# Renaming the offset of the late head slots and the semaphores that announce the spread softmax factors

A Trainium2 kernel in raw Bass, reviewed for correctness before it was run.

## The reference

~~~python
import numpy as np
import jax
import jax.numpy as jnp
def _softmax(x, axis=-1):
    return jax.nn.softmax(x, axis=axis)
def _gelu(x):
    return jax.nn.gelu(x, approximate=True)
def _silu(x):
    return jax.nn.silu(x)
def _sigmoid(x):
    return jax.nn.sigmoid(x)
def _layernorm(x, axis=-1, eps=1e-05):
    m = jnp.mean(x, axis=axis, keepdims=True)
    v = jnp.var(x, axis=axis, keepdims=True)
    return (x - m) / jnp.sqrt(v + eps)
def _scatter_add(tgt, idx, src, axis=0):
    return tgt.at[idx].add(src)
def _segment_sum(src, seg, n):
    return jax.ops.segment_sum(src, seg, n)
kernel_name = 'mk_perceiver_d1_seqx_r2_84c7b0'
def setup_inputs(seed: int=0):
    np.random.seed(seed)
    _w = jnp.asarray
    def _rec_inputs():
        import jax
        import jax.numpy as jnp
        _rk = jax.random.key(seed)
        x = -0.0002928 + 1 * jax.random.normal(jax.random.fold_in(_rk, 1), (1, 256, 512), jnp.float32)
        _lenS = 256 - jax.random.randint(jax.random.fold_in(_rk, 7), (1,), 0, max(1, 256 // 4) + 1, jnp.int32)
        _lenS2 = 25088 - jax.random.randint(jax.random.fold_in(_rk, 8), (1,), 0, max(1, 25088 // 4) + 1, jnp.int32)
        _ctx_1024P = jax.random.normal(jax.random.fold_in(_rk, 11), (1, 16, 512), jnp.float32)
        _ctx_1024c = jax.random.dirichlet(jax.random.fold_in(_rk, 511), 0.3 * jnp.ones((16,), jnp.float32), (1, 25088))
        _ctx_1024t = jnp.einsum('bsk,bkd->bsd', _ctx_1024c, _ctx_1024P)
        _ctx_1024t = _ctx_1024t * jax.lax.rsqrt(jnp.mean(jnp.square(_ctx_1024t)) + 1e-12) * 0.953939
        ctx_1024 = -1.39393e-06 + 0.999914 * (_ctx_1024t + 0.3 * jax.random.normal(jax.random.fold_in(_rk, 611), (1, 25088, 512), jnp.float32))
        _validS = jnp.arange(256)[None, :] < _lenS[:, None]
        _validS2 = jnp.arange(25088)[None, :] < _lenS2[:, None]
        _causal = jnp.tril(jnp.ones((256, 256), dtype=bool))
        mask_1x1xSxS2_ik0 = jnp.where(jnp.broadcast_to(_validS2[0:1, None, None, :], (1, 1, 256, 25088)), 0, 1).astype(jnp.int32)
        return (x, ctx_1024, mask_1x1xSxS2_ik0)
    x, ctx_1024, mask_1x1xSxS2_ik0 = _rec_inputs()
    def _L0_xattn_setup():
        import jax, jax.numpy as jnp
        import numpy as np
        B, S, D, H = (2, 1024, 512, 16)
        HD = D // H
        key = jax.random.key(seed)
        ks = jax.random.split(key, 12)
        sc = 0.02
        inp = {'q': jax.random.normal(ks[0], (B, S, D), jnp.float32), 'k': jax.random.normal(ks[1], (B, S, D), jnp.float32), 'v': jax.random.normal(ks[2], (B, S, D), jnp.float32), 'mask': jnp.tril(jnp.ones((S, S), jnp.int32))[None, None], 'Wq': jax.random.normal(ks[3], (D, D), jnp.float32) * sc, 'bq': jnp.zeros((D,), jnp.float32), 'Wk': jax.random.normal(ks[4], (D, D), jnp.float32) * sc, 'bk': jnp.zeros((D,), jnp.float32), 'Wv': jax.random.normal(ks[5], (D, D), jnp.float32) * sc, 'bv': jnp.zeros((D,), jnp.float32), 'Wf': jax.random.normal(ks[6], (D, D), jnp.float32) * sc, 'bf': jnp.zeros((D,), jnp.float32)}
        return inp
    _L0_xattn_all = _L0_xattn_setup()
    _L0_xattn_in = {k: v for k, v in _L0_xattn_all.items() if k in ('Wq', 'bq', 'Wk', 'bk', 'Wv', 'bv', 'Wf', 'bf')}
    del _L0_xattn_all
    def _L0_attn_setup():
        import jax, jax.numpy as jnp
        import numpy as np
        D_MODEL = 512
        NHEAD = 16
        HEAD_DIM = D_MODEL // NHEAD
        WINDOW = 128
        BATCH = 2
        SEQ = 2048
        def _sliding_window_attention(q, k, v, window):
            B, H, S, D = q.shape
            W = window
            nc = S // W
            qc = q.reshape(B, H, nc, W, D)
            kb = k.reshape(B, H, nc, W, D)
            vb = v.reshape(B, H, nc, W, D)
            kprev = jnp.pad(kb, ((0, 0), (0, 0), (1, 0), (0, 0), (0, 0)))[:, :, :-1]
            vprev = jnp.pad(vb, ((0, 0), (0, 0), (1, 0), (0, 0), (0, 0)))[:, :, :-1]
            k2 = jnp.concatenate([kprev, kb], axis=3)
            v2 = jnp.concatenate([vprev, vb], axis=3)
            scores = jnp.einsum('bhcid,bhcjd->bhcij', qc, k2) / jnp.sqrt(jnp.asarray(D, dtype=q.dtype))
            i = jnp.arange(W)[:, None]
            j = jnp.arange(2 * W)[None, :]
            band = (j >= i + 1) & (j <= i + W)
            c = jnp.arange(nc)[:, None, None]
            valid = band[None] & ((c > 0) | (j[None] >= W))
            neg_inf = jnp.asarray(-jnp.inf, dtype=scores.dtype)
            scores = jnp.where(valid[None, None], scores, neg_inf)
            attn = jax.nn.softmax(scores, axis=-1)
            out = jnp.einsum('bhcij,bhcjd->bhcid', attn, v2)
            return out.reshape(B, H, S, D)
        key = jax.random.key(seed)
        kx, kq, kk, kv, ko = jax.random.split(key, 5)
        scale = 0.02
        return {'x': jax.random.normal(kx, (BATCH, SEQ, D_MODEL), dtype=jnp.float32), 'Wq': jax.random.normal(kq, (D_MODEL, D_MODEL), dtype=jnp.float32) * scale, 'Wk': jax.random.normal(kk, (D_MODEL, D_MODEL), dtype=jnp.float32) * scale, 'Wv': jax.random.normal(kv, (D_MODEL, D_MODEL), dtype=jnp.float32) * scale, 'Wo': jax.random.normal(ko, (D_MODEL, D_MODEL), dtype=jnp.float32) * scale}
    _L0_attn_all = _L0_attn_setup()
    _L0_attn_in = {k: v for k, v in _L0_attn_all.items() if k in ('Wq', 'Wk', 'Wv', 'Wo')}
    del _L0_attn_all
    def _L0_ffn_setup():
        import jax, jax.numpy as jnp
        import numpy as np
        E = 8
        K = 2
        B, S, H = (4, 1024, 512)
        key = jax.random.key(seed)
        k1, k2, k3 = jax.random.split(key, 3)
        hidden_states = jax.random.normal(k1, (B, S, H), dtype=jnp.float32)
        weight = jax.random.normal(k2, (E, H, H), dtype=jnp.float32) * 0.02
        bias = jnp.zeros((E, H), dtype=jnp.float32)
        router_weight = jax.random.normal(k3, (E, H), dtype=jnp.float32) * 0.01
        router_bias = jnp.zeros((E,), dtype=jnp.float32)
        return {'hidden_states': hidden_states, 'weight': weight, 'bias': bias, 'router_weight': router_weight, 'router_bias': router_bias}
    _L0_ffn_all = _L0_ffn_setup()
    _L0_ffn_in = {k: v for k, v in _L0_ffn_all.items() if k in ('weight', 'bias', 'router_weight', 'router_bias')}
    del _L0_ffn_all
    return {'x': x, 'ctx_1024': ctx_1024, 'mask_1x1xSxS2_ik0': mask_1x1xSxS2_ik0, 'L0_xattn_Wq': _L0_xattn_in['Wq'], 'L0_xattn_bq': _L0_xattn_in['bq'], 'L0_xattn_Wk': _L0_xattn_in['Wk'], 'L0_xattn_bk': _L0_xattn_in['bk'], 'L0_xattn_Wv': _L0_xattn_in['Wv'], 'L0_xattn_bv': _L0_xattn_in['bv'], 'L0_xattn_Wf': _L0_xattn_in['Wf'], 'L0_xattn_bf': _L0_xattn_in['bf'], 'L0_attn_Wq': _L0_attn_in['Wq'], 'L0_attn_Wk': _L0_attn_in['Wk'], 'L0_attn_Wv': _L0_attn_in['Wv'], 'L0_attn_Wo': _L0_attn_in['Wo'], 'L0_ffn_weight': _L0_ffn_in['weight'], 'L0_ffn_bias': _L0_ffn_in['bias'], 'L0_ffn_router_weight': _L0_ffn_in['router_weight'], 'L0_ffn_router_bias': _L0_ffn_in['router_bias']}
def reference(x, ctx_1024, mask_1x1xSxS2_ik0, L0_xattn_Wq, L0_xattn_bq, L0_xattn_Wk, L0_xattn_bk, L0_xattn_Wv, L0_xattn_bv, L0_xattn_Wf, L0_xattn_bf, L0_attn_Wq, L0_attn_Wk, L0_attn_Wv, L0_attn_Wo, L0_ffn_weight, L0_ffn_bias, L0_ffn_router_weight, L0_ffn_router_bias):
    import jax
    import jax.numpy as jnp
    def _L0_xattn_ref(q, k, v, mask, Wq, bq, Wk, bk, Wv, bv, Wf, bf):
        import jax, jax.numpy as jnp
        import numpy as np
        B, S, D, H = (2, 1024, 512, 16)
        HD = D // H
        b = q.shape[0]
        qh = (q @ Wq.T + bq).reshape(b, -1, H, HD).transpose(0, 2, 1, 3)
        kh = (k @ Wk.T + bk).reshape(b, -1, H, HD).transpose(0, 2, 1, 3)
        vh = (v @ Wv.T + bv).reshape(b, -1, H, HD).transpose(0, 2, 1, 3)
        scores = jnp.einsum('bhqd,bhkd->bhqk', qh, kh) / jnp.sqrt(jnp.float32(HD))
        scores = jnp.where(mask == 0, jnp.float32(-1000000000.0), scores)
        attn = jax.nn.softmax(scores, axis=-1)
        x = jnp.einsum('bhqk,bhkd->bhqd', attn, vh)
        x = x.transpose(0, 2, 1, 3).reshape(b, -1, D)
        return x @ Wf.T + bf
    def _L0_attn_ref(x, Wq, Wk, Wv, Wo):
        import jax, jax.numpy as jnp
        import numpy as np
        D_MODEL = 512
        NHEAD = 16
        HEAD_DIM = D_MODEL // NHEAD
        WINDOW = 128
        BATCH = 2
        SEQ = 2048
        def _sliding_window_attention(q, k, v, window):
            B, H, S, D = q.shape
            W = window
            nc = S // W
            qc = q.reshape(B, H, nc, W, D)
            kb = k.reshape(B, H, nc, W, D)
            vb = v.reshape(B, H, nc, W, D)
            kprev = jnp.pad(kb, ((0, 0), (0, 0), (1, 0), (0, 0), (0, 0)))[:, :, :-1]
            vprev = jnp.pad(vb, ((0, 0), (0, 0), (1, 0), (0, 0), (0, 0)))[:, :, :-1]
            k2 = jnp.concatenate([kprev, kb], axis=3)
            v2 = jnp.concatenate([vprev, vb], axis=3)
            scores = jnp.einsum('bhcid,bhcjd->bhcij', qc, k2) / jnp.sqrt(jnp.asarray(D, dtype=q.dtype))
            i = jnp.arange(W)[:, None]
            j = jnp.arange(2 * W)[None, :]
            band = (j >= i + 1) & (j <= i + W)
            c = jnp.arange(nc)[:, None, None]
            valid = band[None] & ((c > 0) | (j[None] >= W))
            neg_inf = jnp.asarray(-jnp.inf, dtype=scores.dtype)
            scores = jnp.where(valid[None, None], scores, neg_inf)
            attn = jax.nn.softmax(scores, axis=-1)
            out = jnp.einsum('bhcij,bhcjd->bhcid', attn, v2)
            return out.reshape(B, H, S, D)
        B, S, E = x.shape
        q = (x @ Wq.T).reshape(B, S, NHEAD, HEAD_DIM).transpose(0, 2, 1, 3)
        k = (x @ Wk.T).reshape(B, S, NHEAD, HEAD_DIM).transpose(0, 2, 1, 3)
        v = (x @ Wv.T).reshape(B, S, NHEAD, HEAD_DIM).transpose(0, 2, 1, 3)
        attn_out = _sliding_window_attention(q, k, v, WINDOW)
        attn_out = attn_out.transpose(0, 2, 1, 3).reshape(B, S, E)
        return attn_out @ Wo.T
    def _L0_ffn_ref(hidden_states, weight, bias, router_weight, router_bias):
        import jax, jax.numpy as jnp
        import numpy as np
        E = 8
        K = 2
        B, S, H = (4, 1024, 512)
        b, s, h = hidden_states.shape
        flat = hidden_states.reshape(b * s, h)
        logits = flat @ router_weight.T + router_bias
        scores = jax.nn.softmax(logits, axis=-1)
        _, topk_idx = jax.lax.top_k(scores, K)
        y = jnp.einsum('th,ehk->tek', flat, weight) + bias[None]
        sel = jnp.take_along_axis(y, topk_idx[:, :, None], axis=1)
        out = sel.sum(axis=1).reshape(b, s, h)
        return out
    x = x + _L0_xattn_ref(_layernorm(x, axis=-1), ctx_1024, ctx_1024, mask_1x1xSxS2_ik0, L0_xattn_Wq, L0_xattn_bq, L0_xattn_Wk, L0_xattn_bk, L0_xattn_Wv, L0_xattn_bv, L0_xattn_Wf, L0_xattn_bf)
    x = x + _L0_attn_ref(_layernorm(x, axis=-1), L0_attn_Wq, L0_attn_Wk, L0_attn_Wv, L0_attn_Wo)
    x = x + _L0_ffn_ref(_layernorm(x, axis=-1), L0_ffn_weight, L0_ffn_bias, L0_ffn_router_weight, L0_ffn_router_bias)
    return x
_drawn_inputs = setup_inputs
def setup_inputs(seed=0):
    import zlib
    import numpy as np
    out = dict(_drawn_inputs(seed))
    spreads = {'L0_xattn_bq': (0.0, 0.1),
     'L0_xattn_bk': (0.0, 0.1),
     'L0_xattn_bv': (0.0, 0.1),
     'L0_xattn_bf': (0.0, 0.1),
     'L0_ffn_bias': (0.0, 0.1),
     'L0_ffn_router_bias': (0.0, 0.1)}
    factors = {}
    for name, (base, spread) in spreads.items():
        noise = np.random.default_rng([zlib.crc32(name.encode()), seed]).standard_normal(out[name].shape)
        drawn = base * np.exp(spread * noise) if base else spread * noise
        out[name] = jnp.asarray(drawn.astype(out[name].dtype))
    for name, factor in factors.items():
        out[name] = (out[name] * factor).astype(out[name].dtype)
    return out
~~~

## The kernel before

This version passed the check below.

Parts that the change does not touch are left out, as marked.

~~~python
from contextlib import ExitStack
import concourse.bass as bass
from concourse import mybir
F32 = mybir.dt.float32
BF16 = mybir.dt.bfloat16
I32 = mybir.dt.int32
ALU = mybir.AluOpType
ACT = mybir.ActivationFunctionType
AX = mybir.AxisListType
P = 128
BANK = 512
HEAD_DIM = 32
LN_EPS = 1e-5
MASKED = -1e30
LOWEST = -3e38
TOP_K = 2
def build_perceiver(nc, x, ctx, mask, wq, bq, wk, bk, wv, bv, wf, bf, awq, awk, awv, awo,
                    ffn_w, ffn_b, router_w, router_b, out):
    _, S, D = x.shape
    KEYS = ctx.shape[1]
    E = ffn_w.shape[0]
    H = D // HEAD_DIM
    SCALE = float(HEAD_DIM) ** -0.5
    QT = S // P
    C = D // P
    HG = P // HEAD_DIM
    CHUNK = BANK
    KT = CHUNK // P
    NCHUNK = KEYS // CHUNK
    GROUP = 7
    NGROUP = NCHUNK // GROUP
    PIECE = GROUP * CHUNK
    ACT_CHUNKS = 3
    assert QT == 2 and C == 4 and NGROUP * GROUP == NCHUNK and NCHUNK * CHUNK == KEYS and E == 8
    weights = [wq, wk, wv, awq, awk, awv, wf, awo]
    WQ, WK, WV, AWQ, AWK, AWV, WF, AWO = range(8)
    SLOT = {WQ: 0, WF: 1, AWO: 0}
    PAIR = {WK: 0, WV: 1, AWQ: 2, AWK: 3, AWV: 4}
    NSTAGE = 3
    EARLY_SCANS = {WV: 0}
    NEARLY = len(EARLY_SCANS)
    SCAN_AFTER = (-1, 3, 8)
    WEIGH_AFTER = ((7, 8, 8, 9), (10, 11, 12, 12), (14, 15, 16, 16), (18, 18, 18, 18))
    TURNED = 8
    mask_q = mask.rearrange("a b (t p) k -> p (a b t) k", p=P)
    ctx_k = ctx.rearrange("a k d -> (a k) d")
    with ExitStack() as es:
        def sb(name, shape, dt=F32):
            return es.enter_context(nc.sbuf_tensor(name, shape, dt))
        def sem(name):
            return es.enter_context(nc.semaphore(name))
        def pair(name, shape):
            return sb(name + "_high", shape, BF16), sb(name + "_low", shape, BF16)
        ident = sb("ident", [P, P])
        ones_row = sb("ones_row", [1, P])
        bit_weight = sb("bit_weight", [1, GROUP])
        window = sb("window", [P, 2 * P])
        lower = sb("lower", [P, E, E])
        stage = sb("stage", [P, NSTAGE, C, D])
        wT = sb("wT", [P, 2, C, D])
        wT_high, wT_low = pair("wT", [P, 5, C, D])
        q2_pad = sb("q2_pad", [P, H, S])
        scan_flat = q2_pad[:, :, :].rearrange("p h q -> p (h q)")[:, 0:QT * PIECE // 2]
        scan = scan_flat.bitcast(BF16).rearrange("p (t k) -> p t k", t=QT)
        scan_pairs = scan_flat.bitcast(I32).rearrange("p (t k) -> p t k", t=QT)
        pT_all = sb("pT_all", [P, TURNED * KT * S])
        pT = pT_all[:, :].rearrange("p (b k q) -> p b k q", b=TURNED, k=KT)
        pT2 = pT_all[:, 0:H * 3 * P].rearrange("p (h k) -> p h k", h=H)
        probs_all = sb("probs_all", [P, 3 * QT * CHUNK])
        probs = probs_all[:, :].rearrange("p (b t k) -> p b t k", b=3, t=QT)
        probs2 = probs_all[:, 0:3 * 3 * P].rearrange("p (b k) -> p b k", b=3)
        LATE_PT = 6 * KT * S
        q_full = probs_all[:, 0:C * S].rearrange("p (g q) -> p g q", g=C)
        q_high = pT_all[:, LATE_PT:LATE_PT + C * S // 2].bitcast(BF16).rearrange("p (g q) -> p g q", g=C)
        q_low = pT_all[:, LATE_PT + C * S // 2:LATE_PT + C * S].bitcast(BF16).rearrange("p (g q) -> p g q", g=C)
        q_stack = sb("q_stack", [P, H, S], BF16)
        stage_flat = stage[:, :, :, :].rearrange("p b c d -> p (b c d)")
        k_stack = stage_flat[:, 0:H * CHUNK // 2].bitcast(BF16)\
            .rearrange("p (h k) -> p h k", h=H)
        q_pad = stage_flat[:, 0:HG * S].bitcast(BF16).rearrange("p (j i q) -> p j i q", j=HG, i=2)
        ctx_in = stage_flat[:, H * CHUNK // 2:].rearrange("p (t d) -> p t d", t=KT)
        ctxT_high, ctxT_low = pair("ctxT", [P, C, CHUNK])
        kT_all = sb("kT_all", [P, 2, C * CHUNK // 2])
        kT_high = kT_all[:, 0, :].bitcast(BF16).rearrange("p (c k) -> p c k", c=C)
        kT_low = kT_all[:, 1, :].bitcast(BF16).rearrange("p (c k) -> p c k", c=C)
        k2T = kT_all[:, 0, :].rearrange("p (c k) -> p c k", c=C)
        v = sb("v", [P, KT, D])
        mask_in = sb("mask_in", [P, QT, CHUNK], I32)
        mask_add = sb("mask_add", [P, QT, CHUNK])
        oT = sb("oT", [P, C, S])
        res = sb("res", [P, QT, D])
        xn = mask_add
        xT = sb("xT", [P, C, S])
        xT_high = xT[:, 0:2, :].rearrange("p c s -> p (c s)").bitcast(BF16).rearrange("p (c s) -> p c s", c=C)
        xT_low = xT[:, 2:4, :].rearrange("p c s -> p (c s)").bitcast(BF16).rearrange("p (c s) -> p c s", c=C)
        ln_stats = sb("ln_stats", [P, QT, 6])
        ln_mv = sb("ln_mv", [P, QT, 2])
        ln_rstd = sb("ln_rstd", [P, QT, 1])
        bias_rows = sb("bias_rows", [3 * C, P])
        bias_cols = sb("bias_cols", [P, 3, C])
# ... lines 101 to 122 left out
        m_diff = sb("m_diff", [P, QT, H])
        alpha = sb("alpha", [P, QT, H])
        chunk_sum = sb("chunk_sum", [P, QT, H])
        row_sum = sb("row_sum", [P, QT, H])
        row_inv = sb("row_inv", [P, QT, H])
        logit = sb("logit", [P, QT, E])
        r_max = sb("r_max", [P, QT, 1])
# ... lines 130 to 137 left out
        ps = [es.enter_context(nc.psum_tensor(f"bank{i}", [P, BANK], F32)) for i in range(8)]
# ... lines 139 to 155 left out
        tile_full = sem("tile_full")
        tile_act = sem("tile_act")
        tile_dve = sem("tile_dve")
        scan_act = sem("scan_act")
        scan_dve = sem("scan_dve")
        q_full_ready = sem("q_full_ready")
        q_high_ready = sem("q_high_ready")
        q_low_ready = sem("q_low_ready")
        size_used = sem("size_used")
        first_word_ready = sem("first_word_ready")
        rest_words_ready = sem("rest_words_ready")
        zeros_ready = sem("zeros_ready")
        ctx_turned = sem("ctx_turned")
        mask_used = sem("mask_used")
        ring_full = sem("ring_full")
        ring_act = sem("ring_act")
        ring_dve = sem("ring_dve")
        neg_ready = sem("neg_ready")
        probs_ready = sem("probs_ready")
        pT_full = sem("pT_full")
        pT_act = sem("pT_act")
        pT_dve = sem("pT_dve")
        pv_full = sem("pv_full")
        diff_ready = sem("diff_ready")
        alpha_ready = sem("alpha_ready")
        alphaT_full = sem("alphaT_full")
        fold_step = sem("fold_step")
        neg2_ready = sem("neg2_ready")
        probs2_ready = sem("probs2_ready")
        pT2_full = sem("pT2_full")
        pT2_taken = sem("pT2_taken")
        pv2_full = sem("pv2_full")
        inv_ready = sem("inv_ready")
        wideT_full = sem("wideT_full")
        oT_ready = sem("oT_ready")
        proj_full = sem("proj_full")
        logits_full = sem("logits_full")
        shift_ready = sem("shift_ready")
        exp_ready = sem("exp_ready")
        chosen_ready = sem("chosen_ready")
        chosenT_full = sem("chosenT_full")
        chosenT_ready = sem("chosenT_ready")
        bias_full = sem("bias_full")
        y_full = sem("y_full")
        y_taken = sem("y_taken")
        out_ready = sem("out_ready")
        setup_tiles = [("x", 0), ("x", 1), ("small", 0)]
        setup_tiles += [("w", (WQ, o)) for o in range(C)] + [("q", g) for g in range(C)]
        for w in range(1, 8):
            setup_tiles += [("w", (w, o)) for o in range(C)]
        def taker(n, kind, a):
            if kind in ("q", "small"):
                return "dve"
            if kind == "w" and a[0] in PAIR:
                return "both"
            return "dve" if n % 2 else "act"
        takers = [taker(n, kind, a) for n, (kind, a) in enumerate(setup_tiles)]
        NSETUP = len(setup_tiles)
        w_tile = {a: n for n, (kind, a) in enumerate(setup_tiles) if kind == "w"}
        q_tile = [n for n, (kind, _) in enumerate(setup_tiles) if kind == "q"]
        LATE = NSETUP
        takers += ["both"] * QT + ["act", "dve"] * (C + QT // 2) + ["dve"] * H + ["act", "dve"]
        NLATE = len(takers) - LATE
        RING = 4
# ... lines 220 to 225 left out
        BETWEEN = {0: ("k", 2, 6), 1: ("v", 0, 7), 2: ("v", 1, 6), 3: ("k", 3, 7), 4: ("v", 2, 6), 5: ("v", 3, 7)}
        BANK_OF = {("k", 0): 2, ("k", 1): 3}
        BANK_OF.update({(kind, n): b for kind, n, b in BETWEEN.values()})
        tensor_order = [("ctx", k) for k in range(KT)] + [("k", 0), ("k", 1)]
        vector_order = list(tensor_order)
        for h in range(H):
# ... lines 232 to 243 left out
        RING_ACT = sum(1 for tile in tensor_order if act_takes(tile))
        RING_DVE = sum(1 for tile in tensor_order if dve_takes(tile))
        NFULL = len(tensor_order) - KT
        NSTACK = 4 * HG
        FOLD = 9
# ... lines 249 to 256 left out
        ONE = 1
        NCONST = 4 + 1 + GROUP + 3
# ... lines 259 to 296 left out
        def _(sp):
            def load_weight(w):
                sp.dma_start(stage[:, w % NSTAGE, :, :], weights[w].rearrange("(o p) c -> p o c", p=P))\
                    .then_inc(stage_loaded[w % NSTAGE], 16)
            def load_expert(e):
                n = 8 + e
                sp.dma_start(stage[:, n % NSTAGE, :, :], ffn_w[e].rearrange("(c p) k -> p c k", p=P))\
                    .then_inc(stage_loaded[n % NSTAGE], 16)
            sp.dma_start(res[:, :, :], x.rearrange("a (t p) d -> p (a t) d", p=P)).then_inc(x_loaded, 16)
            for w in range(8):
                if w >= NSTAGE:
                    sp.wait_ge(tile_full, w_tile[(w - NSTAGE, C - 1)] + 1)
                load_weight(w)
            assert AWV % NSTAGE == 2
            def load_chunk(c, d, scanned):
                first = sp.snap(c * CHUNK)
                sp.wait_ge(tile_full, w_tile[(AWV, C - 1)] + 1)
                sp.wait_ge(mask_used, ONE + d)
                sp.wait_ge(ctx_turned, ONE + d * KT)
                sp.dma_start(ctx_in, ctx_k[bass.ds(first, CHUNK), :]
                             .rearrange("(t p) d -> p t d", p=P)).then_inc(ctx_loaded, 16)
                sp.dma_start(mask_in[:, :, :], mask_q[:, :, bass.ds(first, CHUNK)])\
                    .then_inc(mask_loaded, 16)
                stacked = k_stack.rearrange("p (g j) k -> p g j k", j=HG)
                for i, (low_g, high_g) in enumerate(((1, 2), (2, 4))):
                    for part, kT_part in enumerate((kT_high, kT_low)):
                        if i == part == 0:
                            sp.wait_ge(ring_full, ONE + d * NFULL)
                        sp.wait_ge(*(by_act, by_dve)[part](("k", high_g - 1), d))
                        for j in range(HG):
                            for slot in (2 * part, 2 * part + 1):
                                sp.dma_start(stacked[slot * HEAD_DIM:(slot + 1) * HEAD_DIM, low_g:high_g, j, :],
                                             kT_part[j * HEAD_DIM:(j + 1) * HEAD_DIM, low_g:high_g, :])\
                                    .then_inc(k_stacked[i], 16)
            open_chunks(sp, load_chunk)
            sp.wait_ge(wideT_full, 2)
            for e in range(E):
                if e >= NSTAGE:
                    sp.wait_ge(y_full, QT * (e - NSTAGE + 1))
                load_expert(e)
            out_q = out.rearrange("a (t p) d -> p (a t) d", p=P)
            for t in range(QT):
                sp.wait_ge(out_ready, t + 1)
                sp.dma_start(out_q[:, t, :], res[:, t, :]).then_inc(out_stored, 16)
            sp.wait_ge(out_stored, 16 * QT)
        @block.gpsimd
        def _(pool):
            def load_group(g):
                first = (NGROUP - 1 - g) * PIECE
                for t in range(QT):
                    pool.dma_start(scan[:, t, :], mask_q[:, t, first:first + PIECE]).then_inc(scan_loaded, 16)
            pool.sem_inc(size_used, ONE)
            nc.gpsimd.memset(ident[:, :], 0.0).then_inc(pool_step, 1)
            nc.gpsimd.memset(window[:, :], 0.0).then_inc(pool_step, 1)
            nc.gpsimd.memset(lower[:, :, :], 1.0).then_inc(pool_step, 1)
            nc.gpsimd.memset(bits[:, :], 0.0).then_inc(pool_step, 1)
            nc.gpsimd.memset(open_count[:, :, :], 0.0).then_inc(pool_step, 1)
            nc.gpsimd.memset(word_of[:, :], 0.0).then_inc(pool_step, 1)
            nc.gpsimd.memset(any_left[:, :], 0.0).then_inc(pool_step, 1)
            pool.wait_ge(pool_step, 7)
            nc.gpsimd.affine_select(out=ident[:, :], in_=ident[:, :], compare_op=ALU.not_equal, fill=1.0,
# ... lines 358 to 379 left out
            for g in range(NGROUP):
# ... lines 381 to 396 left out
                if g == 0:
# ... lines 398 to 405 left out
                    for j in range(HG):
                        for slot in range(4):
                            pool.dma_start(stacked_q[slot * HEAD_DIM:(slot + 1) * HEAD_DIM, :, j, :],
                                           (q_high, q_low)[slot % 2][j * HEAD_DIM:(j + 1) * HEAD_DIM, :, :])\
                                .then_inc(q_stacked, 16)
                else:
# ... lines 412 to 431 left out
        def _(pe):
            def spread(a, half_full):
                for g in range(C):
                    for t in range(QT):
# ... lines 436 to 492 left out
            def chunk(c, d, scanned):
# ... lines 494 to 496 left out
                def project_v(k, b):
                    products(b[:, :], lambda i, cc: ctxT_parts[i][:, cc, k * P:(k + 1) * P],
                             lambda i, cc: wT_parts[i][:, PAIR[WV], cc, :]).then_inc(ring_full, 1)
                for k in range(KT):
                    if k == 0:
                        pe.wait_ge(ring_dve, ONE + d * RING_DVE)
# ... lines 503 to 505 left out
                    last.then_inc(ctx_turned, 1)
                pe.wait_ge(*taken_in(("ctx", KT - 1), d))
                for g in range(2):
                    project_k(g, ps[BANK_OF[("k", g)]])
# ... lines 510 to 529 left out
                            for n, (q_part, kT_part) in enumerate(((0, kT_high), (1, kT_high), (0, kT_low))):
                                last = nc.tensor.matmul(ps[t][:, :], q_pad[:, h, q_part, t * P:(t + 1) * P],
                                                        kT_part[:, 0, :], start=(n == 0), stop=(n == 2))
                        else:
                            last = nc.tensor.matmul(ps[t][:, :], q_stack[:, h, t * P:(t + 1) * P], k_stack[:, h, :],
                                                    start=True, stop=True)
                        last.then_inc(ring_full, 1)
                def turn_probs(h):
                    for t in range(QT):
                        m = QT * h + t
                        pe.wait_ge(probs_ready, d * QT * H + m + 1)
                        if h >= 2:
                            pe.wait_ge(pT_act if t == 0 else pT_dve, d * H + h - 1)
                        elif h == 0:
                            pe.wait_ge(*taken_in(("k", t), d))
                        b = ps[2 + m % 4]
                        for k in range(KT):
                            last = transpose(b[:, k * P:(k + 1) * P], probs[:, h % 3, t, k * P:(k + 1) * P])
                        last.then_inc(pT_full, 1)
                def weigh_values(g, k):
                    if k == 0:
                        pe.wait_ge(pT_act, d * H + HG * (g + 1))
                        pe.wait_ge(pT_dve, d * H + HG * (g + 1))
                    if g == C - 1 and k == 0:
                        pe.wait_ge(alpha_ready, d + 1)
                        spread(alpha, alphaT_full)
                    if g == k == 0:
                        pe.wait_ge(*taken_in(("v", KT - 2), d))
                        pe.wait_ge(*taken_in(("v", KT - 1), d))
                    b = ps[6 + g // 2]
                    for j in range(HG):
                        h = HG * g + j
                        rows = slice(j * HEAD_DIM, (j + 1) * HEAD_DIM)
                        last = nc.tensor.matmul(b[rows, (g % 2) * S:(g % 2 + 1) * S],
                                                v[:, k, h * HEAD_DIM:(h + 1) * HEAD_DIM],
                                                pT[:, h % TURNED, k, :], start=(k == 0), stop=(k == KT - 1),
                                                tile_position=(0, j * HEAD_DIM))
                    if k == KT - 1:
                        last.then_inc(pv_full, 1)
                for i in range(H + 3):
                    if i < H:
                        scores(i)
                    if i in BETWEEN:
                        project_between(i)
                    if 2 <= i < H + 2:
                        turn_probs(i - 2)
                    for g, steps in enumerate(WEIGH_AFTER):
                        for k in range(KT):
                            if steps[k] == i:
                                weigh_values(g, k)
            open_chunks(pe, chunk)
            def project(w, n, bias_row=None):
                if bias_row is not None:
                    for t in range(QT):
                        nc.tensor.matmul(ps[t][:, :], ones_row[:, :], bias_row[:, :], start=True, stop=False)
                for t in range(QT):
                    for g in range(C):
                        if t == 0 and g % 2 == 0:
                            pe.wait_ge(oT_ready, 2 * (n - 1) + g // 2 + 1)
                        last = nc.tensor.matmul(ps[t][:, :], oT[:, g, t * P:(t + 1) * P], wT[:, SLOT[w], g, :],
                                                start=(g == 0 and bias_row is None), stop=(g == C - 1))
                    last.then_inc(proj_full, 1)
            pe.wait_ge(inv_ready, 1)
            spread(row_inv, wideT_full)
            project(WF, 1, bf_row)
            def late(n):
                if n >= RING:
                    pe.wait_ge(*taken(LATE + n - RING))
                return ps[n % RING]
            def late_wait(n):
                pe.wait_ge(*taken(LATE + n))
            for t in range(QT):
                b = late(t)
                pe.wait_ge(norm_ready, QT + t + 1)
                for c in range(C):
                    last = transpose(b[:, c * P:(c + 1) * P], xn[:, t, c * P:(c + 1) * P])
                last.then_inc(tile_full, 1)
            late_wait(0)
            late_wait(1)
            for i, w in enumerate((AWQ, AWK)):
                for g in range(C):
                    b = late(QT + C * i + g)
                    products(b[:, 0:S], lambda i, c: wT_parts[i][:, PAIR[w], c, g * P:(g + 1) * P],
                             lambda i, c: xT_parts[i][:, c, :]).then_inc(tile_full, 1)
            for t in range(QT):
                b = late(QT + 2 * C + t)
                products(b[:, :], lambda i, c: xT_parts[i][:, c, t * P:(t + 1) * P],
                         lambda i, c: wT_parts[i][:, PAIR[AWV], c, :]).then_inc(tile_full, 1)
            def scores2(h):
# ... lines 619 to 634 left out
            def weigh_values2(g):
                pe.wait_ge(pT2_taken, HG * (g + 1))
                if g == 0:
                    late_wait(QT + 2 * C)
                    late_wait(QT + 2 * C + 1)
                b = ps[6 + g // 2]
                at = (g % 2) * S
                for k, vt, col, first, final in ((0, 0, 0, True, True), (1, 0, P, True, False),
                                                 (2, 1, P, False, True)):
                    for j in range(HG):
                        h = HG * g + j
                        rows = slice(j * HEAD_DIM, (j + 1) * HEAD_DIM)
                        last = nc.tensor.matmul(b[rows, at + col:at + col + P],
                                                v[:, vt, h * HEAD_DIM:(h + 1) * HEAD_DIM],
                                                pT2[:, h, k * P:(k + 1) * P], start=first, stop=final,
                                                tile_position=(0, j * HEAD_DIM))
                last.then_inc(pv2_full, 1)
            for i in range(H + 3):
                if i < H:
                    scores2(i)
                if 2 <= i < H + 2:
                    turn_probs2(i - 2)
                if i >= 6 and (i - 6) % HG == 0:
                    weigh_values2((i - 6) // HG)
            pe.wait_ge(inv_ready, 2)
            spread(row_inv, wideT_full)
            project(AWO, 2)
            for t in range(QT):
                pe.wait_ge(norm_ready, 2 * QT + t + 1)
                for c in range(C):
                    last = transpose(ps[2 + t][:, c * P:(c + 1) * P], xn[:, t, c * P:(c + 1) * P])
                last.then_inc(tile_full, 1)
            pe.wait_ge(*taken(LATE + NLATE - 2))
            pe.wait_ge(*taken(LATE + NLATE - 1))
            for t in range(QT):
                nc.tensor.matmul(ps[4][:, t * E:(t + 1) * E], ones_row[:, :], rb_row[:, :], start=True, stop=False)
                for c in range(C):
                    last = nc.tensor.matmul(ps[4][:, t * E:(t + 1) * E], xT[:, c, t * P:(t + 1) * P],
                                            rwT[:, c, :], start=False, stop=(c == C - 1))
            last.then_inc(logits_full, 1)
            def expert(n):
                e, t = n // QT, n % QT
                pe.wait_ge(stage_loaded[(8 + e) % NSTAGE], 16 * ((8 + e) // NSTAGE + 1))
                if n >= 4:
                    pe.wait_ge(y_taken, n - 3)
                b = ps[n % 4]
                for c in range(C):
                    last = nc.tensor.matmul(b[:, :], xT[:, c, t * P:(t + 1) * P], stage[:, (8 + e) % NSTAGE, c, :],
                                            start=(c == 0), stop=(c == C - 1))
                last.then_inc(y_full, 1)
            for n in range(4):
# ... lines 686 to 697 left out
        def _(act):
# ... lines 699 to 740 left out
            for w in range(8):
# ... lines 742 to 744 left out
                if w == WQ:
                    act.wait_ge(q_full_ready, 1)
                    nc.scalar.activation(q_high, q_full, ACT.Copy).then_inc(q_high_ready, 1)
                if w in EARLY_SCANS:
                    scan_group(EARLY_SCANS[w])
            act.wait_ge(pad_cleared, 1)
            act.wait_ge(q_low_ready, 1)
            for j in range(HG):
                rows = slice(j * HEAD_DIM, (j + 1) * HEAD_DIM)
                nc.scalar.activation(q_pad[rows, j, 0, :], q_high[rows, 0, :], ACT.Copy).then_inc(q_padded, 1)
            def chunk(c, d, scanned):
                for n in range(KT):
                    act.wait_ge(ctx_turned, ONE + d * KT + n + 1)
                    nc.scalar.activation(ctxT_high[:, :, n * P:(n + 1) * P],
                                         ps[n][:, :].rearrange("p (c k) -> p c k", c=C), ACT.Copy)\
# ... lines 760 to 773 left out
                for i in range(H + 2):
# ... lines 775 to 782 left out
                    if i == H:
                        act.wait_ge(diff_ready, d + 1)
                        nc.scalar.activation(alpha[:, :, :], m_diff[:, :, :], ACT.Exp).then_inc(alpha_ready, 1)
                    if i >= 2:
                        h = i - 2
# ... lines 788 to 790 left out
                        nc.scalar.activation(pT[:, h % TURNED, :, 0:P],
                                             ps[2 + QT * h % 4][:, :].rearrange("p (k q) -> p k q", k=KT),
                                             ACT.Copy).then_inc(pT_act, 1)
                    if i in SCAN_AFTER:
# ... lines 795 to 836 left out
        def _(dve):
# ... lines 838 to 896 left out
            for w in range(8):
# ... lines 898 to 900 left out
                if w == WQ:
# ... lines 902 to 905 left out
                    dve.wait_ge(q_high_ready, 1)
                    nc.vector.tensor_tensor(q_low, q_full, q_high, ALU.subtract).then_inc(q_low_ready, 1)
                if w in EARLY_SCANS:
                    scan_group(EARLY_SCANS[w])
            dve.wait_ge(pad_cleared, 1)
            dve.wait_ge(q_low_ready, 1)
            for j in range(HG):
                rows = slice(j * HEAD_DIM, (j + 1) * HEAD_DIM)
                nc.vector.tensor_copy(q_pad[rows, j, 1, :], q_low[rows, 0, :]).then_inc(q_padded, 1)
            def chunk(c, d, scanned):
                fold = [0]
                def fold_link(ins):
                    fold[0] += 1
                    ins.then_inc(fold_step, 1)
                    dve.wait_ge(fold_step, ONE + d * FOLD + fold[0])
                for n in range(KT):
                    dve.wait_ge(ring_act, d * RING_ACT + n + 1)
                    nc.vector.tensor_tensor(ctxT_low[:, :, n * P:(n + 1) * P],
# ... lines 924 to 943 left out
                for i in range(H + 2):
# ... lines 945 to 956 left out
                        nc.vector.tensor_scalar(m_neg[:, :, i:i + 1], m_new[:, :, i:i + 1], -1.0, None, ALU.mult)\
                            .then_inc(neg_ready, 1)
                        if i - 1 in BETWEEN:
                            take(*BETWEEN[i - 1][:2])
                    if i == H - 1:
                        fold_link(nc.vector.tensor_tensor(m_diff[:, :, :], m_run[:, :, :], m_new[:, :, :],
                                                          ALU.subtract))
                        dve.sem_inc(diff_ready, 1)
                    if i >= 2:
                        h = i - 2
                        dve.wait_ge(pT_full, ONE + d * QT * H + QT * h + 2)
                        if h >= TURNED:
                            dve.wait_ge(pv_full, d * C + (h - TURNED) // HG + 1)
                        nc.vector.tensor_copy(pT[:, h % TURNED, :, P:2 * P],
                                              ps[2 + (QT * h + 1) % 4][:, :]
                                              .rearrange("p (k q) -> p k q", k=KT)).then_inc(pT_dve, 1)
                    if i in SCAN_AFTER:
                        scan_one(dve, scan_group, scanned)
                dve.wait_ge(probs_ready, (d + 1) * QT * H)
                dve.wait_ge(alpha_ready, d + 1)
                fold_link(nc.vector.tensor_tensor(row_sum[:, :, :], row_sum[:, :, :], alpha[:, :, :], ALU.mult))
                fold_link(nc.vector.tensor_tensor(row_sum[:, :, :], row_sum[:, :, :], chunk_sum[:, :, :], ALU.add))
                fold_link(nc.vector.tensor_copy(m_run[:, :, :], m_new[:, :, :]))
                halves = [oT[:, 2 * b:2 * b + 2, :].rearrange("p g q -> p (g q)") for b in range(2)]
                for b, half in enumerate(halves):
                    dve.wait_ge(alphaT_full, d * 2 + b + 1)
                    fold_link(nc.vector.tensor_tensor(half, half, ps[4 + b][:, :], ALU.mult))
                for b, half in enumerate(halves):
                    dve.wait_ge(pv_full, d * C + 2 * (b + 1))
                    fold_link(nc.vector.tensor_tensor(half, half, ps[6 + b][:, :], ALU.add))
                assert fold[0] == FOLD
            open_chunks(dve, chunk, scan_group)
            def invert_sums():
                nc.vector.reciprocal(row_inv[:, :, :], row_sum[:, :, :]).then_inc(inv_ready, 1)
            invert_sums()
            for b in range(2):
                dve.wait_ge(wideT_full, b + 1)
                half = oT[:, 2 * b:2 * b + 2, :].rearrange("p g q -> p (g q)")
                link(nc.vector.tensor_tensor(half, half, ps[4 + b][:, :], ALU.mult))
                for g in (2 * b, 2 * b + 1):
                    link(nc.vector.tensor_scalar(oT[:, g, :], oT[:, g, :], bias_cols[:, 2, g:g + 1], None, ALU.add))
                dve.sem_inc(oT_ready, 1)
            def add_projection(n):
                for t in range(QT):
                    dve.wait_ge(proj_full, QT * n + t + 1)
                    link(nc.vector.tensor_tensor(res[:, t, :], res[:, t, :], ps[t][:, :], ALU.add))
            add_projection(0)
            layer_norm()
            def late_wait(n):
                dve.wait_ge(tile_full, LATE + n + 1)
                return ps[n % RING]
            for t in range(QT):
                b = late_wait(t)
                dve.wait_ge(tile_act, act_took(LATE + t))
                nc.vector.tensor_tensor(xT_low[:, :, t * P:(t + 1) * P], b[:, :].rearrange("p (c q) -> p c q", c=C),
                                        xT_high[:, :, t * P:(t + 1) * P], ALU.subtract).then_inc(tile_dve, 1)
            dve.wait_ge(zeros_ready, 1)
            for g in (1, 3):
                b = late_wait(QT + g)
                for j in range(HG):
                    rows = slice(j * HEAD_DIM, (j + 1) * HEAD_DIM)
                    last = nc.vector.tensor_scalar(q2_pad[rows, HG * g + j, :], b[rows, 0:S], SCALE, None, ALU.mult)
# ... lines 1019 to 1022 left out
            b = late_wait(QT + 2 * C + 1)
            nc.vector.tensor_copy(v[:, 1, :], b[:, :]).then_inc(tile_dve, 1)
            for i in range(H + 2):
                if i < H:
                    b = late_wait(2 * QT + 2 * C + i)
                    if i >= 3:
                        dve.wait_ge(pT2_full, i - 2)
                    p2 = probs2[:, i % 3, :]
                    nc.vector.tensor_tensor_reduce(p2[:, 0:P], b[:, 0:P], window[:, P:], 1.0, LOWEST,
                                                   ALU.add, ALU.max, m_new[:, 0, i:i + 1])
                    nc.vector.tensor_tensor_reduce(p2[:, P:], b[:, P:3 * P], window[:, :], 1.0, LOWEST,
                                                   ALU.add, ALU.max, m_new[:, 1, i:i + 1]).then_inc(tile_dve, 1)
                    dve.wait_ge(*taken(LATE + 2 * QT + 2 * C + i))
                    nc.vector.tensor_scalar(m_neg[:, :, i:i + 1], m_new[:, :, i:i + 1], -1.0, None, ALU.mult)\
                        .then_inc(neg2_ready, 1)
                if i >= 2:
                    h = i - 2
                    dve.wait_ge(pT2_full, h + 1)
                    nc.vector.tensor_copy(pT2[:, h, :], ps[4 + h % 2][:, 0:3 * P]).then_inc(pT2_taken, 1)
            dve.wait_ge(probs2_ready, H)
            invert_sums()
            for g in range(2):
                dve.wait_ge(pv2_full, 2 * g + 2)
                half = oT[:, 2 * g:2 * g + 2, :].rearrange("p g q -> p (g q)")
                link(nc.vector.tensor_copy(half, ps[6 + g][:, :]))
                dve.wait_ge(wideT_full, 2 + g + 1)
                link(nc.vector.tensor_tensor(half, half, ps[4 + g][:, :], ALU.mult))
                dve.sem_inc(oT_ready, 1)
            add_projection(1)
            layer_norm()
            dve.wait_ge(tile_full, LATE + NLATE)
            nc.vector.tensor_copy(xT[:, :, P:2 * P], ps[3][:, :].rearrange("p (c q) -> p c q", c=C))\
                .then_inc(tile_dve, 1)
            dve.wait_ge(logits_full, 1)
            logits = ps[4][:, 0:QT * E].rearrange("p (t e) -> p t e", t=QT)
            link(nc.vector.tensor_reduce(r_max[:, :, :], logits, AX.X, ALU.max))
            link(nc.vector.tensor_tensor(logit[:, :, :], logits, r_max[:, :, :].broadcast_to([P, QT, E]),
                                         ALU.subtract))
            dve.sem_inc(shift_ready, 1)
            dve.wait_ge(exp_ready, 1)
            link(nc.vector.tensor_reduce(r_sum[:, :, :], score[:, :, :], AX.X, ALU.add))
            link(nc.vector.reciprocal(r_inv[:, :, :], r_sum[:, :, :]))
            link(nc.vector.tensor_tensor(score[:, :, :], score[:, :, :], r_inv[:, :, :].broadcast_to([P, QT, E]),
                                         ALU.mult))
            for t in range(QT):
                other = score[:, t, :].unsqueeze(1).broadcast_to([P, E, E])
                own = score[:, t, :].unsqueeze(2).broadcast_to([P, E, E])
                nc.vector.tensor_tensor(above[:, t, :, :], other, own, ALU.is_gt)
                link(nc.vector.tensor_tensor(tied[:, t, :, :], other, own, ALU.is_equal))
                link(nc.vector.tensor_tensor(tied[:, t, :, :], tied[:, t, :, :], lower[:, :, :], ALU.mult))
                link(nc.vector.tensor_tensor(above[:, t, :, :], above[:, t, :, :], tied[:, t, :, :], ALU.add))
# ... lines 1074 to 1090 left out
_INS = ['x', 'ctx_1024', 'mask_1x1xSxS2_ik0', 'L0_xattn_Wq', 'L0_xattn_bq', 'L0_xattn_Wk', 'L0_xattn_bk',
        'L0_xattn_Wv', 'L0_xattn_bv', 'L0_xattn_Wf', 'L0_xattn_bf', 'L0_attn_Wq', 'L0_attn_Wk', 'L0_attn_Wv',
        'L0_attn_Wo', 'L0_ffn_weight', 'L0_ffn_bias', 'L0_ffn_router_weight', 'L0_ffn_router_bias']
def kernel(**inputs):
# ... lines 1095 to 1099 left out
    for name in _INS:
        a = np.ascontiguousarray(inputs[name])
        arrays[f"in_{name}"] = a
        args.append(nc.dram_tensor(f"in_{name}", a.shape, mybir.dt.from_np(a.dtype), kind="ExternalInput").ap())
    out = nc.dram_tensor("out_x", inputs['x'].shape, F32, kind="ExternalOutput").ap()
# ... lines 1105 to 1108 left out
~~~

## The change

The change gives three names a clearer meaning. The offset into `pT_all` where the split queries live becomes `LATE_HEADS`. The semaphore for the spread rescale factor becomes `alpha_spread`, and the one for the spread inverse row sums becomes `inv_spread`. Layout, instruction order and all semaphore counts are meant to stay as they were.

~~~diff
--- before.py
+++ after.py
@@ -68,12 +68,12 @@
         pT2 = pT_all[:, 0:H * 3 * P].rearrange("p (h k) -> p h k", h=H)
         probs_all = sb("probs_all", [P, 3 * QT * CHUNK])
         probs = probs_all[:, :].rearrange("p (b t k) -> p b t k", b=3, t=QT)
         probs2 = probs_all[:, 0:3 * 3 * P].rearrange("p (b k) -> p b k", b=3)
-        LATE_PT = 6 * KT * S
+        LATE_HEADS = 6 * KT * S
         q_full = probs_all[:, 0:C * S].rearrange("p (g q) -> p g q", g=C)
-        q_high = pT_all[:, LATE_PT:LATE_PT + C * S // 2].bitcast(BF16).rearrange("p (g q) -> p g q", g=C)
-        q_low = pT_all[:, LATE_PT + C * S // 2:LATE_PT + C * S].bitcast(BF16).rearrange("p (g q) -> p g q", g=C)
+        q_high = pT_all[:, LATE_HEADS:LATE_HEADS + C * S // 2].bitcast(BF16).rearrange("p (g q) -> p g q", g=C)
+        q_low = pT_all[:, LATE_HEADS + C * S // 2:LATE_HEADS + C * S].bitcast(BF16).rearrange("p (g q) -> p g q", g=C)
         q_stack = sb("q_stack", [P, H, S], BF16)
         stage_flat = stage[:, :, :, :].rearrange("p b c d -> p (b c d)")
         k_stack = stage_flat[:, 0:H * CHUNK // 2].bitcast(BF16)\
             .rearrange("p (h k) -> p h k", h=H)
@@ -177,17 +177,17 @@
         pT_dve = sem("pT_dve")
         pv_full = sem("pv_full")
         diff_ready = sem("diff_ready")
         alpha_ready = sem("alpha_ready")
-        alphaT_full = sem("alphaT_full")
+        alpha_spread = sem("alpha_spread")
         fold_step = sem("fold_step")
         neg2_ready = sem("neg2_ready")
         probs2_ready = sem("probs2_ready")
         pT2_full = sem("pT2_full")
         pT2_taken = sem("pT2_taken")
         pv2_full = sem("pv2_full")
         inv_ready = sem("inv_ready")
-        wideT_full = sem("wideT_full")
+        inv_spread = sem("inv_spread")
         oT_ready = sem("oT_ready")
         proj_full = sem("proj_full")
         logits_full = sem("logits_full")
         shift_ready = sem("shift_ready")
@@ -328,9 +328,9 @@
                                 sp.dma_start(stacked[slot * HEAD_DIM:(slot + 1) * HEAD_DIM, low_g:high_g, j, :],
                                              kT_part[j * HEAD_DIM:(j + 1) * HEAD_DIM, low_g:high_g, :])\
                                     .then_inc(k_stacked[i], 16)
             open_chunks(sp, load_chunk)
-            sp.wait_ge(wideT_full, 2)
+            sp.wait_ge(inv_spread, 2)
             for e in range(E):
                 if e >= NSTAGE:
                     sp.wait_ge(y_full, QT * (e - NSTAGE + 1))
                 load_expert(e)
@@ -551,9 +551,9 @@
                         pe.wait_ge(pT_act, d * H + HG * (g + 1))
                         pe.wait_ge(pT_dve, d * H + HG * (g + 1))
                     if g == C - 1 and k == 0:
                         pe.wait_ge(alpha_ready, d + 1)
-                        spread(alpha, alphaT_full)
+                        spread(alpha, alpha_spread)
                     if g == k == 0:
                         pe.wait_ge(*taken_in(("v", KT - 2), d))
                         pe.wait_ge(*taken_in(("v", KT - 1), d))
                     b = ps[6 + g // 2]
@@ -589,9 +589,9 @@
                         last = nc.tensor.matmul(ps[t][:, :], oT[:, g, t * P:(t + 1) * P], wT[:, SLOT[w], g, :],
                                                 start=(g == 0 and bias_row is None), stop=(g == C - 1))
                     last.then_inc(proj_full, 1)
             pe.wait_ge(inv_ready, 1)
-            spread(row_inv, wideT_full)
+            spread(row_inv, inv_spread)
             project(WF, 1, bf_row)
             def late(n):
                 if n >= RING:
                     pe.wait_ge(*taken(LATE + n - RING))
@@ -656,9 +656,9 @@
                     turn_probs2(i - 2)
                 if i >= 6 and (i - 6) % HG == 0:
                     weigh_values2((i - 6) // HG)
             pe.wait_ge(inv_ready, 2)
-            spread(row_inv, wideT_full)
+            spread(row_inv, inv_spread)
             project(AWO, 2)
             for t in range(QT):
                 pe.wait_ge(norm_ready, 2 * QT + t + 1)
                 for c in range(C):
@@ -978,9 +978,9 @@
                 fold_link(nc.vector.tensor_tensor(row_sum[:, :, :], row_sum[:, :, :], chunk_sum[:, :, :], ALU.add))
                 fold_link(nc.vector.tensor_copy(m_run[:, :, :], m_new[:, :, :]))
                 halves = [oT[:, 2 * b:2 * b + 2, :].rearrange("p g q -> p (g q)") for b in range(2)]
                 for b, half in enumerate(halves):
-                    dve.wait_ge(alphaT_full, d * 2 + b + 1)
+                    dve.wait_ge(alpha_spread, d * 2 + b + 1)
                     fold_link(nc.vector.tensor_tensor(half, half, ps[4 + b][:, :], ALU.mult))
                 for b, half in enumerate(halves):
                     dve.wait_ge(pv_full, d * C + 2 * (b + 1))
                     fold_link(nc.vector.tensor_tensor(half, half, ps[6 + b][:, :], ALU.add))
@@ -989,9 +989,9 @@
             def invert_sums():
                 nc.vector.reciprocal(row_inv[:, :, :], row_sum[:, :, :]).then_inc(inv_ready, 1)
             invert_sums()
             for b in range(2):
-                dve.wait_ge(wideT_full, b + 1)
+                dve.wait_ge(inv_spread, b + 1)
                 half = oT[:, 2 * b:2 * b + 2, :].rearrange("p g q -> p (g q)")
                 link(nc.vector.tensor_tensor(half, half, ps[4 + b][:, :], ALU.mult))
                 for g in (2 * b, 2 * b + 1):
                     link(nc.vector.tensor_scalar(oT[:, g, :], oT[:, g, :], bias_cols[:, 2, g:g + 1], None, ALU.add))
@@ -1044,9 +1044,9 @@
             for g in range(2):
                 dve.wait_ge(pv2_full, 2 * g + 2)
                 half = oT[:, 2 * g:2 * g + 2, :].rearrange("p g q -> p (g q)")
                 link(nc.vector.tensor_copy(half, ps[6 + g][:, :]))
-                dve.wait_ge(wideT_full, 2 + g + 1)
+                dve.wait_ge(inv_spread, 2 + g + 1)
                 link(nc.vector.tensor_tensor(half, half, ps[4 + g][:, :], ALU.mult))
                 dve.sem_inc(oT_ready, 1)
             add_projection(1)
             layer_norm()
~~~

## The check

The check is the build for the chip, then a run in the instruction-level simulator with its race detector on. The run must end, and the outputs must be finite and agree with the reference within bounds. The ways it can end:

A. it passes
B. a data race: two accesses to the same memory (SBUF, PSUM or DRAM) that nothing orders, a PSUM bank conflict among them
C. a semaphore race: a wait that different increments can meet, or an increment or clear that is not ordered with a wait and can change what the wait sees
D. deadlock or hang: instructions wait on each other for ever, whether the build finds the cycle, the simulator stops, or the run times out
E. NaN or inf turns up in an output or on the way
F. wrong values: finite, but they differ from the reference by more than the check allows
G. a read of memory that was never written or still holds another tile's data, or an access out of bounds
H. the build refuses the kernel: no space, an operand or instruction that the hardware rules do not allow, or a check of the builder such as low-precision accumulation
I. the chip stops the program with an error

## The review, before the run

The diff has nine hunks. Each replaces lines one for one, so no instruction is added, moved or removed. The risks are a rename that missed a use, a new name that shadows another object, and a wait that ended up on the wrong semaphore.

**`LATE_PT` to `LATE_HEADS`.** The expression is still `6 * KT * S` = 6·4·256 = 6144 words.
- `q_high` covers 6144 to 6656 and `q_low` covers 6656 to 7168, both inside the 8·4·256 = 8192 words of `pT_all`.
- Each 512-word F32 range bitcasts to 1024 BF16 elements, which matches `(g q)` = 4·256.
- All three shown lines changed. The value is consumed on the lines directly after its definition, so a later object of the same name could not move the views.

**`alphaT_full` to `alpha_spread`.** There is one definition, one producer and one consumer, and all three changed.
- PE runs `spread(alpha, alpha_spread)` once per chunk, at `g == C - 1 and k == 0`, after `alpha_ready` reaches `d + 1`.
- DVE waits `d * 2 + b + 1`, which needs two increments per chunk, one per half. The helper takes the semaphore as its parameter `half_full`, so its body needs no edit.
- The DVE multiply out of `ps[4 + b]` therefore still follows the matmuls that fill that bank.

**`wideT_full` to `inv_spread`.** There is one definition, two producers on PE, two wait sites on DVE and one on SP. All six lines changed.
- The first `spread(row_inv, inv_spread)` takes the count to 2. DVE waits 1 and 2 for `b` = 0 and 1.
- The second spread takes it to 4. DVE waits `2 + g + 1`, which is 3 and 4.
- SP's `sp.wait_ge(inv_spread, 2)` still holds back the first `load_expert` writes into `stage`, which aliases `k_stack`, `q_pad` and `ctx_in`. PE reaches that count only after its chunk loop.

**Crossing the two names.** A swap of `alpha_spread` and `inv_spread` would hang the kernel or open a race. Both `row_inv` spreads use `inv_spread`, and the `alpha` spread uses `alpha_spread`. The chunk wait uses `alpha_spread`, and the two waits after the loop use `inv_spread`. No site is crossed.

**Allocation.** Both `sem(...)` calls keep their positions in the list, so the allocation order and the number of semaphores are unchanged. Neither new name repeats a semaphore or tensor name in the shown code.

**Shadowing.** No shown local, parameter or loop variable is called `alpha_spread`, `inv_spread` or `LATE_HEADS`. The helper is `spread`, and `LATE = NSETUP` is a separate name that existed before.

**Unchanged behaviour.** Matmul start and stop flags, PSUM banks, tile positions, dtypes, DMA counts and buffer reuse are the same as in the version that passed. The simulator sees the same program, so races, uninitialised reads and numerics carry over.

**Least trusted place.** The omitted stretches deserve the least trust, above all the ACT body, the start of the DVE body and the body of `spread`. An old name left there would stop the build with a Python name error. The two semaphores have complete producer and consumer sets in the shown code: PE fills `ps[4]` and `ps[5]`, and DVE reads them. ACT's visible role in this path ends at `alpha_ready`, so a hidden use is unlikely.

Chances: A 96%, B 0.5%, C 0.5%, D 0.5%, E 0.2%, F 0.5%, G 0.3%, H 1.3%, I 0.2%.

Forecast: A

## The result

The version passed the check.

## Why

The pass follows from what the change is. Each of the nine hunks swaps a name line for line, and the version before it passed the same check. No operand, count, bank or engine differs in the printed lines, so the orderings below are the old ones under new names.

**Offset.** `LATE_HEADS = 6 * KT * S` is 6·4·256 = 6144. `q_high` takes words 6144 to 6656 and `q_low` takes 6656 to 7168, inside the 8192 words of `pT_all`. The views are built two and three lines below the definition. `LATE = NSETUP` is a different name and comes later.

**Rescale factor in each chunk.** PE fills banks 4 and 5 with `spread(alpha, alpha_spread)`, and `spread` takes the semaphore as its argument `half_full`. The rest of its body is left out, so the banks and the two increments per call are read off the waits and reads on DVE. DVE waits with `dve.wait_ge(alpha_spread, d * 2 + b + 1)` before it reads `ps[4 + b]`. That needs two increments per chunk: 1 and 2 for d = 0, then 3 and 4 for d = 1.

Suppose this wait had been renamed to `inv_spread`. In DVE's code order the chunk wait comes first and `invert_sums()` after the chunk loop. In PE's code order `pe.wait_ge(inv_ready, 1)` comes before the first `spread(row_inv, inv_spread)`. DVE would wait for a count that PE gives only after an `inv_ready` which DVE itself gives later, and both would stop (not run).

**Inverse sums after the loop.** The first spread brings `inv_spread` to 2, and DVE waits for 1 and 2. The second brings it to 4, and DVE waits for `2 + g + 1`, which is 3 and 4.

Had the first of these waits been given `alpha_spread`, one chunk would already have satisfied it. DVE could then multiply by `ps[4 + b]` while PE was still writing the new factors there, which is a race on a PSUM bank (not run).

**Expert loads.** `sp.wait_ge(inv_spread, 2)` holds back `load_expert`, whose target `stage` also holds `k_stack`, `q_pad` and `ctx_in`. PE raises that count only after `open_chunks(pe, chunk)`. With `alpha_spread` in that place, the wait could be met after one chunk, and an expert could land on `stage` while PE still read `k_stack` for scores (not run).

**Missed name.** After the change neither `alphaT_full` nor `wideT_full` nor `LATE_PT` is defined in the printed code. A leftover use in code the build executes would stop it with a Python name error. The build completed, so none was left on that path.

**Position.** Both `sem(...)` calls stay at the same place in the list, between the same neighbours, so the number and order of semaphores do not move.

The run does not separate the renames from one another, and no wrong rename was tried. The outcomes given for such slips rest on reading the code.

## On a chip

No run on a chip is shown; the change leaves every instruction as it was, so what was open for the earlier version stays open. The Trainium skill's page "ScalarE: Activation LUTs" gives a measured `exp` error of up to 165 ULP on trn2 for inputs in [1,2), and this kernel picks two experts by comparing softmax scores, so a token with nearly tied scores could be routed differently there; nothing shown says how closely the simulator follows that table.

## The review in hindsight

The review was right. The deciding step was to list each new name's definition, producers and consumers, match them to the old set, and then count the values: two per chunk for `alpha_spread`, and 2 then 4 for `inv_spread`. The check against crossing, "No site is crossed", closed, for the shown sites, a kind of rename slip that Python would not report; the check for shadowing covered another.

One place is thinner than it could be. The review says that a swap "would hang the kernel or open a race" without saying which site gives which. The code settles it for three of the waits. The chunk wait on `inv_spread` would hang, because `invert_sums()` stands after the loop on DVE. The first wait after the loop on `alpha_spread` would be met too early. SP's wait on `alpha_spread` could release the expert loads into `stage` too soon. This does not touch the forecast.

## What to carry to other kernels

When semaphores are renamed, list for each new name its definition, every producer and every wait, and compare that list with the old name's. A forgotten old name stops the build if its line is executed and nothing else in scope bears that name, but two live names swapped with each other raise no name error, so check each wait against the bank or buffer it protects. Then recount increments against wait values once, and confirm that nothing else in scope already has the new name.
